# Rescheduling of the sync engine's DMA queue: a longer peeled start, a shorter look-ahead for main loads, earlier first stores and a new order of loads and stores within a step

A Trainium2 kernel in raw Bass, reviewed for correctness before it was run.

## The reference

~~~python
import numpy as np
import jax
import jax.numpy as jnp
def _softmax(x, axis=-1):
    return jax.nn.softmax(x, axis=axis)
def _gelu(x):
    return jax.nn.gelu(x, approximate=True)
def _silu(x):
    return jax.nn.silu(x)
def _sigmoid(x):
    return jax.nn.sigmoid(x)
def _layernorm(x, axis=-1, eps=1e-5):
    m = jnp.mean(x, axis=axis, keepdims=True)
    v = jnp.var(x, axis=axis, keepdims=True)
    return (x - m) / jnp.sqrt(v + eps)
def _scatter_add(tgt, idx, src, axis=0):
    return tgt.at[idx].add(src)
def _segment_sum(src, seg, n):
    return jax.ops.segment_sum(src, seg, n)
kernel_name = 'mk_conv_seq_d1_conv_nchw256_86b073'
def setup_inputs(seed: int = 0):
    np.random.seed(seed)
    _w = jnp.asarray
    def _rec_inputs():
        import jax
        import jax.numpy as jnp
        _gk = jax.random.key(seed)
        x = -0.0002091 + 1 * jax.random.normal(jax.random.fold_in(_gk, 1), (32, 256, 56, 56), jnp.float32)
        return x
    x = _rec_inputs()
    def _L0_conv_setup():
        import jax, jax.numpy as jnp
        import numpy as np
        EPS = 1e-05
        @jax.custom_vjp
        def binarize(x):
            return jnp.where(x >= 0, 1.0, -1.0).astype(x.dtype)
        def _bin_fwd(x):
            return (binarize(x), x)
        def _bin_bwd(x, g):
            return (g * (jnp.abs(x) <= 1.0).astype(g.dtype),)
        binarize.defvjp(_bin_fwd, _bin_bwd)
        def bconv3x3(x, w, stride=1):
            bx = binarize(x)
            bw = binarize(w)
            return jax.lax.conv_general_dilated(bx, bw, window_strides=(stride, stride), padding=[(1, 1), (1, 1)], dimension_numbers=('NCHW', 'OIHW', 'NCHW'))
        def bn(x, gamma, beta, mean, var):
            inv = gamma / jnp.sqrt(var + EPS)
            return x * inv[None, :, None, None] + (beta - mean * inv)[None, :, None, None]
        def channel_shuffle(x, groups=2):
            b, c, h, w = x.shape
            x = x.reshape(b, groups, c // groups, h, w)
            x = jnp.transpose(x, (0, 2, 1, 3, 4))
            return x.reshape(b, c, h, w)
        def hardtanh(x):
            return jnp.clip(x, -1.0, 1.0)
        key = jax.random.key(seed)
        ks = jax.random.split(key, 13)
        P = 128
        inp = {'x': jax.random.normal(ks[0], (32, 2 * P, 56, 56), jnp.float32), 'w1': jax.random.normal(ks[1], (P, P, 3, 3), jnp.float32) * 0.05, 'w2': jax.random.normal(ks[2], (P, P, 3, 3), jnp.float32) * 0.05, 'bn1_gamma': jax.random.uniform(ks[3], (P,), jnp.float32, 0.5, 1.5), 'bn1_beta': jax.random.normal(ks[4], (P,), jnp.float32) * 0.1, 'bn1_mean': jax.random.normal(ks[5], (P,), jnp.float32), 'bn1_var': jax.random.uniform(ks[6], (P,), jnp.float32, 0.5, 1.5), 'bn2_gamma': jax.random.uniform(ks[7], (P,), jnp.float32, 0.5, 1.5), 'bn2_beta': jax.random.normal(ks[8], (P,), jnp.float32) * 0.1, 'bn2_mean': jax.random.normal(ks[9], (P,), jnp.float32), 'bn2_var': jax.random.uniform(ks[10], (P,), jnp.float32, 0.5, 1.5), 'move0_bias': jax.random.normal(ks[11], (P,), jnp.float32) * 0.01, 'move1_bias': jax.random.normal(ks[12], (P,), jnp.float32) * 0.01}
        return inp
    _L0_conv_all = _L0_conv_setup()
    _L0_conv_in = {k: v for k, v in _L0_conv_all.items() if k in ('w1', 'w2', 'bn1_gamma', 'bn1_beta', 'bn1_mean', 'bn1_var', 'bn2_gamma', 'bn2_beta', 'bn2_mean', 'bn2_var', 'move0_bias', 'move1_bias', )}
    del _L0_conv_all
    return {
        "x": x,
        "L0_conv_w1": _L0_conv_in["w1"],
        "L0_conv_w2": _L0_conv_in["w2"],
        "L0_conv_bn1_gamma": _L0_conv_in["bn1_gamma"],
        "L0_conv_bn1_beta": _L0_conv_in["bn1_beta"],
        "L0_conv_bn1_mean": _L0_conv_in["bn1_mean"],
        "L0_conv_bn1_var": _L0_conv_in["bn1_var"],
        "L0_conv_bn2_gamma": _L0_conv_in["bn2_gamma"],
        "L0_conv_bn2_beta": _L0_conv_in["bn2_beta"],
        "L0_conv_bn2_mean": _L0_conv_in["bn2_mean"],
        "L0_conv_bn2_var": _L0_conv_in["bn2_var"],
        "L0_conv_move0_bias": _L0_conv_in["move0_bias"],
        "L0_conv_move1_bias": _L0_conv_in["move1_bias"],
    }
def reference(x, L0_conv_w1, L0_conv_w2, L0_conv_bn1_gamma, L0_conv_bn1_beta, L0_conv_bn1_mean, L0_conv_bn1_var, L0_conv_bn2_gamma, L0_conv_bn2_beta, L0_conv_bn2_mean, L0_conv_bn2_var, L0_conv_move0_bias, L0_conv_move1_bias):
    import jax
    import jax.numpy as jnp
    def _L0_conv_ref(x, w1, w2, bn1_gamma, bn1_beta, bn1_mean, bn1_var, bn2_gamma, bn2_beta, bn2_mean, bn2_var, move0_bias, move1_bias):
        import jax, jax.numpy as jnp
        import numpy as np
        EPS = 1e-05
        @jax.custom_vjp
        def binarize(x):
            return jnp.where(x >= 0, 1.0, -1.0).astype(x.dtype)
        def _bin_fwd(x):
            return (binarize(x), x)
        def _bin_bwd(x, g):
            return (g * (jnp.abs(x) <= 1.0).astype(g.dtype),)
        binarize.defvjp(_bin_fwd, _bin_bwd)
        def bconv3x3(x, w, stride=1):
            bx = binarize(x)
            bw = binarize(w)
            return jax.lax.conv_general_dilated(bx, bw, window_strides=(stride, stride), padding=[(1, 1), (1, 1)], dimension_numbers=('NCHW', 'OIHW', 'NCHW'))
        def bn(x, gamma, beta, mean, var):
            inv = gamma / jnp.sqrt(var + EPS)
            return x * inv[None, :, None, None] + (beta - mean * inv)[None, :, None, None]
        def channel_shuffle(x, groups=2):
            b, c, h, w = x.shape
            x = x.reshape(b, groups, c // groups, h, w)
            x = jnp.transpose(x, (0, 2, 1, 3, 4))
            return x.reshape(b, c, h, w)
        def hardtanh(x):
            return jnp.clip(x, -1.0, 1.0)
        P = w1.shape[0]
        x_act, x_idle = (x[:, :P], x[:, P:])
        residual = x_act
        out = bn(bconv3x3(x_act, w1, stride=1), bn1_gamma, bn1_beta, bn1_mean, bn1_var)
        out = hardtanh(out + residual)
        x_idle = x_idle + move0_bias[None, :, None, None]
        out = channel_shuffle(jnp.concatenate([out, x_idle], axis=1))
        x_act2, x_idle2 = (out[:, :P], out[:, P:])
        residual = x_act2
        out = bn(bconv3x3(x_act2, w2, stride=1), bn2_gamma, bn2_beta, bn2_mean, bn2_var)
        out = hardtanh(out + residual)
        x_idle2 = x_idle2 + move1_bias[None, :, None, None]
        out = channel_shuffle(jnp.concatenate([out, x_idle2], axis=1))
        return out
    def _gn(v, G=32, eps=1e-5):
        B_, C_, H_, W_ = v.shape
        g = v.reshape(B_, G, C_ // G, H_, W_)
        m = jnp.mean(g, axis=(2, 3, 4), keepdims=True)
        s = jnp.var(g, axis=(2, 3, 4), keepdims=True)
        return ((g - m) / jnp.sqrt(s + eps)).reshape(v.shape)
    def _ln_c(v, eps=1e-6):
        m = jnp.mean(v, axis=1, keepdims=True)
        s = jnp.var(v, axis=1, keepdims=True)
        return (v - m) / jnp.sqrt(s + eps)
    def _ln_t(v, eps=1e-5):
        m = jnp.mean(v, axis=-1, keepdims=True)
        s = jnp.var(v, axis=-1, keepdims=True)
        return (v - m) / jnp.sqrt(s + eps)
    def _to_tokens(v):
        B_, C_, H_, W_ = v.shape
        return v.reshape(B_, C_, H_ * W_).transpose(0, 2, 1)
    def _from_tokens(t, like):
        B_, C_, H_, W_ = like.shape
        return t.transpose(0, 2, 1).reshape(B_, C_, H_, W_)
    x = _L0_conv_ref(x, L0_conv_w1, L0_conv_w2, L0_conv_bn1_gamma, L0_conv_bn1_beta, L0_conv_bn1_mean, L0_conv_bn1_var, L0_conv_bn2_gamma, L0_conv_bn2_beta, L0_conv_bn2_mean, L0_conv_bn2_var, L0_conv_move0_bias, L0_conv_move1_bias)
    return x
_drawn_inputs = setup_inputs
def setup_inputs(seed=0):
    import zlib
    import numpy as np
    out = dict(_drawn_inputs(seed))
    spreads = {}
    factors = {'L0_conv_bn2_beta': 4.816, 'L0_conv_bn2_var': 2.829, 'L0_conv_move1_bias': 8.0}
    for name, (base, spread) in spreads.items():
        noise = np.random.default_rng([zlib.crc32(name.encode()), seed]).standard_normal(out[name].shape)
        drawn = base * np.exp(spread * noise) if base else spread * noise
        out[name] = jnp.asarray(drawn.astype(out[name].dtype))
    for name, factor in factors.items():
        out[name] = (out[name] * factor).astype(out[name].dtype)
    return out
~~~

## The kernel before

This version passed the check below.

~~~python
import concourse.bass as bass
from concourse import mybir
from contextlib import ExitStack
IMAGES = 32
P = 128
HALF = P // 2
SIDE = 56
PIX = SIDE * SIDE
TAPS = 9
EPS = 1e-5
RADIX = 2047.0
ROUNDER = 1.5 * 2.0 ** 23
HROWS = SIDE // 2
VROWS = HROWS + 2
PITCH = SIDE + 2
CHUNK_ROWS = 7
CHUNKS = HROWS // CHUNK_ROWS
CHUNK = CHUNK_ROWS * SIDE
BANK = 512
HPIX = HROWS * SIDE
MAIN_SLOTS = 8
SIDE_SLOTS = 4
AHEAD = 3
AHEAD_AT_START = 5
GAMMA, BETA, MEAN, VAR, MOVE0, MOVE1 = 0, 2, 4, 6, 8, 9
def steps(fori, unroll, head, turns, count=IMAGES + 3):
    for c in range(head):
        yield 0, c
    with fori(0, turns) as it:
        for c in range(head, head + unroll):
            yield it, c
    for c in range(head, count - unroll * turns):
        yield turns, c
def image(it, c, unroll=MAIN_SLOTS):
    if isinstance(it, int) and not 0 <= unroll * it + c < IMAGES:
        return None
    return it * unroll + c
def main_slot(it, c):
    return c % MAIN_SLOTS, it + c // MAIN_SLOTS
def is_last(n):
    return isinstance(n, int) and n == IMAGES - 1
def in_halves(n):
    return isinstance(n, int) and n >= IMAGES - 2
def ended(n, half=0):
    return n + 1 + half + (n - (IMAGES - 2) if in_halves(n) else 0)
def buffers(k, n):
    if k == 1 and isinstance(n, int) and n == IMAGES - 2:
        return 0, IMAGES
    if k == 1 and is_last(n):
        return 1, IMAGES - 2
    return k, n
def side_slot(it, c):
    return c % SIDE_SLOTS, it * (MAIN_SLOTS // SIDE_SLOTS) + c // SIDE_SLOTS
def binary_block(nc, x, w1, w2, params, out):
    fp32, fp16 = mybir.dt.float32, mybir.dt.float16
    ALU, ACT = mybir.AluOpType, mybir.ActivationFunctionType
    ctx = ExitStack()
    with ctx:
        def sb(name, shape, dt):
            return ctx.enter_context(nc.sbuf_tensor(name, shape, dt))
        def sem(name):
            return ctx.enter_context(nc.semaphore(name))
        main = [sb(f"main{s}", [P, PIX], fp32) for s in range(MAIN_SLOTS)]
        side = [sb(f"side{s}", [P, PIX], fp32) for s in range(SIDE_SLOTS)]
        upper = [sb(f"upper{k}", [P, VROWS * SIDE], fp16) for k in (1, 2)]
        lower = [sb(f"lower{k}", [P, VROWS * SIDE], fp16) for k in (1, 2)]
        packed = [sb(f"packed{k}", [P, 2 + VROWS * PITCH + 2], fp16) for k in (1, 2)]
        rounded = [sb(f"rounded{k}", [P, HPIX], fp32) for k in (1, 2)]
        low_conv = [sb(f"low_conv{k}", [P, HPIX], fp16) for k in (1, 2)]
        signs = [sb(f"signs{k}", [P, TAPS * P], fp16) for k in (1, 2)]
        unpack = sb("unpack", [P, P], fp16)
        par = sb("par", [P, 10], fp32)
        t = sb("t", [P, 32], fp32)
        conv = [ctx.enter_context(nc.psum_tensor(f"conv{k}", [P, CHUNKS * BANK], fp32)) for k in (1, 2)]
        raw_w = [main[MAIN_SLOTS - 1][:, k * TAPS * P:(k + 1) * TAPS * P] for k in (0, 1)]
        sv, ss, sr, sq, inv = (t[:, 2 * k:2 * k + 2] for k in range(5))
        bias, gain, low, high = (t[:, 2 * k:2 * k + 2] for k in range(5, 9))
        shift = t[:, 18:19]
        thresh = t[:, 19:20]
        side_add = t[:, 20:21]
        mean_inv = t[:, 22:24]
        clip_bias = t[:, 24:26]
        s_par = sem("s_par")
        s_w = [sem(f"s_w{k}") for k in (1, 2)]
        s_var = sem("s_var")
        s_sqrt = sem("s_sqrt")
        s_chain = sem("s_chain")
        s_params = sem("s_params")
        s_unpack0 = sem("s_unpack0")
        s_unpack = sem("s_unpack")
        s_signs = [sem(f"s_signs{k}") for k in (1, 2)]
        act_in = [sem(f"act_in{s}") for s in range(MAIN_SLOTS)]
        mix_in = [sem(f"mix_in{s}") for s in range(MAIN_SLOTS)]
        main_out = [sem(f"main_out{s}") for s in range(MAIN_SLOTS)]
        side_in = [sem(f"side_in{s}") for s in range(SIDE_SLOTS)]
        side_out = [sem(f"side_out{s}") for s in range(SIDE_SLOTS)]
        upper_ready = [sem(f"upper_ready{k}") for k in (1, 2)]
        lower_ready = [sem(f"lower_ready{k}") for k in (1, 2)]
        packed_ready = [sem(f"packed_ready{k}") for k in (1, 2)]
        conv_ready = [sem(f"conv_ready{k}") for k in (1, 2)]
        rounded_ready = [sem(f"rounded_ready{k}") for k in (1, 2)]
        low_ready = [sem(f"low_ready{k}") for k in (1, 2)]
        up_ready = [sem(f"up_ready{k}") for k in (1, 2)]
        low_summed = [sem(f"low_summed{k}") for k in (1, 2)]
        up_summed = [sem(f"up_summed{k}") for k in (1, 2)]
        clipped = [sem(f"clipped{k}") for k in (1, 2)]
        moved = sem("moved")
        side_added = sem("side_added")
        out_final = sem("out_final")
        def rows(tile, first, count, pitch=SIDE):
            return tile[:, first * pitch:(first + count) * pitch]
        def bank_view(k):
            return conv[k][:, :].rearrange("p (c n) -> p c n", n=BANK)[:, :, 0:CHUNK]
        def chunk_view(ap):
            return ap.rearrange("p (c n) -> p c n", n=CHUNK)
        block = ctx.enter_context(nc.Block())
        @block.sync
        def _(sp):
            sp.dma_start(par[:, :], params).then_inc(s_par, 16)
            def channels(n, first, count):
                return x[bass.ds(n, 1), first:first + count, :].rearrange("a p n -> (a p) n")
            def load_act(it, c, reused=True):
                slot, turn = main_slot(it, c)
                if reused:
                    sp.wait_ge(main_out[slot], turn * 32)
                sp.dma_start(main[slot][:, :], channels(image(it, c), 0, P)).then_inc(act_in[slot], 16)
            def load_side(it, c, reused=True):
                slot, turn = side_slot(it, c)
                if reused:
                    sp.wait_ge(side_out[slot], turn * 32)
                sp.dma_start(side[slot][0:HALF, :], channels(image(it, c), P + HALF, HALF)).then_inc(side_in[slot], 16)
            def load_mix(it, c):
                slot, turn = main_slot(it, c)
                sp.wait_ge(moved, image(it, c) + 1)
                sp.dma_start(main[slot][HALF:P, :], channels(image(it, c), P, HALF)).then_inc(mix_in[slot], 16)
            def store(n, tile, first, channel, done, row=0, count=SIDE):
                pixels = slice(row * SIDE, (row + count) * SIDE)
                dst = out[bass.ds(n, 1), :, channel, pixels].rearrange("a j n -> (a j) n")
                sp.dma_start(dst, tile[first:first + HALF, pixels]).then_inc(done, 16)
            sp.dma_start(raw_w[0], w1).then_inc(s_w[0], 16)
            load_act(0, 0, reused=False)
            sp.dma_start(raw_w[1], w2).then_inc(s_w[1], 16)
            for c in range(1, 6):
                load_act(0, c, reused=False)
                if c <= 3:
                    load_side(0, c - 1, reused=False)
            for it, c in steps(sp.Fori, MAIN_SLOTS, head=5, turns=3, count=IMAGES + 4):
                peeled = isinstance(it, int) and it == 0
                leaving, done = image(it, c - 1), image(it, c - 4)
                def mix_f():
                    if leaving is not None:
                        load_mix(it, c - 1)
                def act():
                    for a in ({0: (), 1: (6,), 2: (7,), 3: (), 4: ()}[c] if peeled else (c + 3,)):
                        if image(it, a) is not None:
                            if peeled and a == MAIN_SLOTS - 1:
                                sp.wait_ge(s_signs[0], 1)
                                sp.wait_ge(s_signs[1], 1)
                            load_act(it, a, reused=not peeled or a >= MAIN_SLOTS)
                def side_load():
                    for a in ({0: (), 1: (3,), 2: (4,), 3: (5,), 4: (6,)}[c] if peeled else (c + 2,)):
                        if image(it, a) is not None:
                            load_side(it, a, reused=not peeled or a >= SIDE_SLOTS)
                def hi():
                    if leaving is not None:
                        slot = side_slot(it, c - 1)[0]
                        store(leaving, side[slot], HALF, 1, side_out[slot])
                def out_():
                    if done is not None:
                        slot = main_slot(it, c - 4)[0]
                        parts = ((HROWS, HROWS), (0, HROWS)) if in_halves(done) else ((0, SIDE),)
                        for part, (row, count) in enumerate(parts):
                            sp.wait_ge(out_final, ended(done, part))
                            store(done, main[slot], HALF, 2, main_out[slot], row, count)
                            store(done, main[slot], 0, 0, main_out[slot], row, count)
                def lo():
                    if leaving is not None:
                        slot = side_slot(it, c - 1)[0]
                        sp.wait_ge(side_added, leaving + 1)
                        store(leaving, side[slot], 0, 3, side_out[slot])
                for f in 'mshlao':
                    dict(m=mix_f,a=act,s=side_load,h=hi,o=out_,l=lo)[f]()
            for s in range(SIDE_SLOTS):
                sp.wait_ge(side_out[s], 32 * (IMAGES // SIDE_SLOTS))
            for s in range(MAIN_SLOTS):
                sp.wait_ge(main_out[s], 32 * (IMAGES // MAIN_SLOTS + in_halves(IMAGES - MAIN_SLOTS + s)))
        @block.vector
        def _(dve):
            links = [0]
            def link(ins):
                links[0] += 1
                ins.then_inc(s_chain, 1)
                dve.wait_ge(s_chain, links[0])
            def take_upper(k, src, thr, n, reused=True):
                if reused:
                    dve.wait_ge(packed_ready[k], n)
                nc.vector.tensor_scalar(rows(upper[k], 1, HROWS + 1), rows(src, 0, HROWS + 1), thr, (RADIX + 1) / 2,
                                        ALU.is_ge, ALU.subtract).then_inc(upper_ready[k], 1)
            def take_lower(k, src, thr, n, reused=True):
                if reused:
                    dve.wait_ge(packed_ready[k], n)
                nc.vector.tensor_scalar(rows(lower[k], 0, HROWS + 1), rows(src, HROWS - 1, HROWS + 1), thr, RADIX,
                                        ALU.is_ge, ALU.mult).then_inc(lower_ready[k], 1)
            def pack(k, n, reused=True):
                b, users = buffers(k, n)
                dve.wait_ge(upper_ready[k], n + 1)
                dve.wait_ge(lower_ready[k], n + 1)
                if reused:
                    dve.wait_ge(conv_ready[b], users)
                inner = packed[b][:, 2:2 + VROWS * PITCH].rearrange("p (r c) -> p r c", c=PITCH)[:, :, 0:SIDE]
                nc.vector.tensor_tensor(inner, upper[k][:, :].rearrange("p (r c) -> p r c", c=SIDE),
                                        lower[k][:, :].rearrange("p (r c) -> p r c", c=SIDE),
                                        ALU.add).then_inc(packed_ready[k], 1)
            def sum_low(k, tile, n):
                dve.wait_ge(low_ready[k], n + 1)
                nc.vector.scalar_tensor_tensor(out=rows(tile, HROWS, HROWS), in0=low_conv[buffers(k, n)[0]][:, :],
                                               scalar=gain[:, k:k + 1], in1=rows(tile, HROWS, HROWS),
                                               op0=ALU.mult, op1=ALU.add).then_inc(low_summed[k], 1)
            def sum_up(k, tile, n):
                dve.wait_ge(up_ready[k], n + 1)
                x_up = chunk_view(rows(tile, 0, HROWS))
                nc.vector.scalar_tensor_tensor(out=x_up, in0=bank_view(buffers(k, n)[0]), scalar=gain[:, k:k + 1], in1=x_up,
                                               op0=ALU.mult, op1=ALU.add).then_inc(up_summed[k], 1)
            def clip(k, part, *sums):
                for summed, n in sums:
                    dve.wait_ge(summed[k], n + 1)
                nc.vector.tensor_scalar(part, part, high[:, k:k + 1], low[:, k:k + 1],
                                        ALU.min, ALU.max).then_inc(clipped[k], 1)
            for k in (0, 1):
                nc.vector.memset(rows(upper[k], 0, 1), -RADIX / 2)
                nc.vector.memset(rows(lower[k], VROWS - 1, 1), RADIX / 2)
                ins = nc.vector.memset(packed[k][:, :], 0.0)
            link(ins)
            dve.wait_ge(s_par, 16)
            nc.vector.tensor_scalar(sv, par[:, VAR:VAR + 2], EPS, None, ALU.add).then_inc(s_var, 1)
            dve.wait_ge(s_sqrt, 1)
            link(nc.vector.reciprocal(sr, ss))
            link(nc.vector.tensor_tensor(sq, sv, sr, ALU.mult))
            link(nc.vector.tensor_tensor(sr, ss, sq, ALU.add))
            link(nc.vector.tensor_scalar(sq, sr, 0.5, None, ALU.mult))
            link(nc.vector.reciprocal(sr, sq))
            link(nc.vector.tensor_tensor(inv, par[:, GAMMA:GAMMA + 2], sr, ALU.mult))
            link(nc.vector.tensor_tensor(mean_inv, par[:, MEAN:MEAN + 2], inv, ALU.mult))
            link(nc.vector.tensor_tensor(bias, par[:, BETA:BETA + 2], mean_inv, ALU.subtract))
            link(nc.vector.tensor_scalar(gain, inv, 2.0, None, ALU.mult))
            link(nc.vector.tensor_copy(shift[0:HALF, :], bias[0:HALF, 0:1]))
            link(nc.vector.tensor_copy(shift[HALF:P, :], par[HALF:P, MOVE0:MOVE0 + 1]))
            link(nc.vector.tensor_scalar(thresh, shift, -1.0, None, ALU.mult))
            link(nc.vector.tensor_copy(clip_bias[:, 0:1], bias[:, 0:1]))
            link(nc.vector.tensor_tensor(clip_bias[:, 1:2], bias[:, 1:2], shift, ALU.add))
            link(nc.vector.tensor_scalar(low, clip_bias, -1.0, -1.0, ALU.mult, ALU.add))
            link(nc.vector.tensor_scalar(high, clip_bias, -1.0, 1.0, ALU.mult, ALU.add))
            link(nc.vector.tensor_tensor(side_add[0:HALF, :], par[0:HALF, MOVE0:MOVE0 + 1],
                                         par[0:HALF, MOVE1:MOVE1 + 1], ALU.add))
            nc.vector.tensor_tensor(side_add[HALF:P, :], bias[HALF:P, 0:1], par[HALF:P, MOVE1:MOVE1 + 1],
                                    ALU.add).then_inc(s_params, 1)
            dve.wait_ge(s_params, 1)
            def take_signs(k):
                dve.wait_ge(s_w[k], 16)
                link(nc.vector.tensor_scalar(signs[k][:, :], raw_w[k], 0.0, 2.0, ALU.is_ge, ALU.mult))
                nc.vector.tensor_scalar(signs[k][:, :], signs[k][:, :], 1.0, None, ALU.subtract).then_inc(s_signs[k], 1)
            take_signs(0)
            dve.wait_ge(act_in[0], 16)
            take_upper(0, main[0], 0.0, 0, reused=False)
            take_lower(0, main[0], 0.0, 0, reused=False)
            pack(0, 0, reused=False)
            take_signs(1)
            for it, c in steps(dve.Fori, MAIN_SLOTS, head=4, turns=3):
                now, leaving, before, last, ahead = (image(it, c + d) for d in (0, -1, -2, -3, 1))
                if before is not None:
                    slot, turn = main_slot(it, c - 2)
                    dve.wait_ge(mix_in[slot], turn * 16 + 16)
                    dve.wait_ge(clipped[0], before + 1)
                    take_upper(1, main[slot], thresh, before, reused=last is not None)
                if leaving is not None:
                    clip(0, main[main_slot(it, c - 1)[0]][:, :], (low_summed, leaving), (up_summed, leaving))
                if before is not None:
                    take_lower(1, main[slot], thresh, before, reused=last is not None)
                if ahead is not None:
                    slot, turn = main_slot(it, c + 1)
                    dve.wait_ge(act_in[slot], turn * 16 + 16)
                    take_upper(0, main[slot], 0.0, ahead)
                if before is not None:
                    pack(1, before, reused=last is not None)
                if last is not None:
                    tile = main[main_slot(it, c - 3)[0]]
                    if in_halves(last):
                        sum_low(1, tile, last)
                        clip(1, rows(tile, HROWS, HROWS), (low_summed, last))
                        sum_up(1, tile, last)
                        clip(1, rows(tile, 0, HROWS), (up_summed, last))
                        continue
                    sum_up(1, tile, last)
                    sum_low(1, tile, last)
                if ahead is not None:
                    take_lower(0, main[slot], 0.0, ahead)
                if last is not None:
                    clip(1, tile[:, :], (low_summed, last), (up_summed, last))
                if ahead is not None:
                    pack(0, ahead)
                if now is not None:
                    tile = main[main_slot(it, c)[0]]
                    sum_up(0, tile, now)
                    sum_low(0, tile, now)
        @block.tensor
        def _(pe):
            def taps(k, n, first, count):
                b = buffers(k, n)[0]
                for tap in range(first, first + count):
                    kh, kw = divmod(tap, 3)
                    for chunk in range(CHUNKS):
                        at = 2 + (chunk * CHUNK_ROWS + kh) * PITCH + kw - 1
                        window = packed[b][:, at:at + CHUNK_ROWS * PITCH].rearrange("p (r c) -> p r c", c=PITCH)
                        ins = nc.tensor.matmul(conv[b][:, chunk * BANK:chunk * BANK + CHUNK],
                                               signs[k][:, tap * P:(tap + 1) * P], window[:, :, 0:SIDE],
                                               start=(tap == 0), stop=(tap == TAPS - 1))
                return ins
            def take_off(k, n):
                b = buffers(k, n)[0]
                pe.wait_ge(low_ready[k], n + 1)
                for chunk in range(CHUNKS):
                    ins = nc.tensor.matmul(conv[b][:, chunk * BANK:chunk * BANK + CHUNK], unpack[:, :],
                                           low_conv[b][:, chunk * CHUNK:(chunk + 1) * CHUNK],
                                           start=False, stop=True, skip_group_check=True)
                ins.then_inc(up_ready[k], 1)
            pe.wait_ge(s_signs[0], 1)
            pe.wait_ge(s_signs[1], 1)
            pe.wait_ge(s_unpack, 1)
            for it, c in steps(pe.Fori, 1, head=3, turns=IMAGES - 3):
                now, before, last = (image(it, c - d, 1) for d in (0, 2, 3))
                if now is not None:
                    pe.wait_ge(packed_ready[0], now + 1)
                    if not isinstance(now, int) or now > 0:
                        pe.wait_ge(up_summed[0], now)
                    taps(0, now, 0, 5)
                if last is not None and not is_last(before):
                    take_off(1, last)
                if now is not None:
                    taps(0, now, 5, TAPS - 5).then_inc(conv_ready[0], 1)
                if before is not None:
                    pe.wait_ge(packed_ready[1], before + 1)
                    if last is not None:
                        b, users = buffers(1, before)
                        pe.wait_ge(up_summed[b], users)
                    taps(1, before, 0, 4)
                if now is not None:
                    take_off(0, now)
                if is_last(before):
                    take_off(1, last)
                if before is not None:
                    taps(1, before, 4, TAPS - 4).then_inc(conv_ready[1], 1)
        @block.scalar
        def _(act_engine):
            act_engine.wait_ge(s_var, 1)
            nc.scalar.activation(ss, sv, ACT.Sqrt).then_inc(s_sqrt, 1)
            act_engine.wait_ge(s_params, 1)
            def round_low(k, n):
                act_engine.wait_ge(conv_ready[k], n + 1)
                b = buffers(k, n)[0]
                nc.scalar.activation(chunk_view(rounded[b][:, :]), bank_view(b), ACT.Copy, bias=ROUNDER,
                                     scale=1.0 / RADIX).then_inc(rounded_ready[k], 1)
            def narrow_low(k, n, reused):
                act_engine.wait_ge(rounded_ready[k], n + 1)
                b, users = buffers(k, n)
                if reused:
                    act_engine.wait_ge(low_summed[b], users)
                    act_engine.wait_ge(up_ready[b], users)
                nc.scalar.activation(low_conv[b][:, :], rounded[b][:, :], ACT.Copy, bias=-ROUNDER,
                                     scale=1.0).then_inc(low_ready[k], 1)
            for it, c in steps(act_engine.Fori, MAIN_SLOTS, head=4, turns=3):
                now, leaving, before, last = (image(it, c - d) for d in (0, 1, 2, 3))
                if leaving is not None:
                    slot, turn = side_slot(it, c - 1)
                    tile = main[main_slot(it, c - 1)[0]]
                    act_engine.wait_ge(side_in[slot], turn * 16 + 16)
                    act_engine.wait_ge(clipped[0], leaving + 1)
                    nc.scalar.activation(side[slot][HALF:P, :], tile[HALF:P, :], ACT.Identity,
                                         bias=side_add[HALF:P, :]).then_inc(moved, 1)
                if now is not None:
                    round_low(0, now)
                    narrow_low(0, now, reused=not isinstance(now, int) or now > 0)
                if leaving is not None:
                    nc.scalar.activation(side[slot][0:HALF, :], side[slot][0:HALF, :], ACT.Identity,
                                         bias=side_add[0:HALF, :]).then_inc(side_added, 1)
                if last is not None:
                    tile = main[main_slot(it, c - 3)[0]]
                    parts = (rows(tile, HROWS, HROWS), rows(tile, 0, HROWS)) if in_halves(last) else (tile[:, :],)
                    for part, done in enumerate(parts):
                        if part == 1 and is_last(before):
                            round_low(1, before)
                            narrow_low(1, before, reused=True)
                        act_engine.wait_ge(clipped[1], ended(last, part))
                        nc.scalar.activation(done, done, ACT.Identity,
                                             bias=clip_bias[:, 1:2]).then_inc(out_final, 1)
                if before is not None and not is_last(before):
                    round_low(1, before)
                    narrow_low(1, before, reused=last is not None)
        @block.gpsimd
        def _(pool):
            nc.gpsimd.memset(unpack[:, :], 0.0).then_inc(s_unpack0, 1)
            pool.wait_ge(s_unpack0, 1)
            nc.gpsimd.affine_select(out=unpack[:, :], in_=unpack[:, :], compare_op=ALU.not_equal, fill=-RADIX,
                                    base=0, pattern=[[-1, P]], channel_multiplier=1).then_inc(s_unpack, 1)
def kernel(x, L0_conv_w1, L0_conv_w2, L0_conv_bn1_gamma, L0_conv_bn1_beta, L0_conv_bn1_mean, L0_conv_bn1_var,
           L0_conv_bn2_gamma, L0_conv_bn2_beta, L0_conv_bn2_mean, L0_conv_bn2_var, L0_conv_move0_bias,
           L0_conv_move1_bias):
    import numpy as np
    import concourse.bacc as bacc
    from concourse.bass_utils import run_bass_kernel_spmd
    even, odd = np.arange(0, P, 2), np.arange(1, P, 2)
    order = np.concatenate([even, odd])
    a = [np.asarray(v) for v in (L0_conv_bn1_gamma, L0_conv_bn2_gamma, L0_conv_bn1_beta, L0_conv_bn2_beta,
                                 L0_conv_bn1_mean, L0_conv_bn2_mean, L0_conv_bn1_var, L0_conv_bn2_var)]
    for k in (1, 3, 5, 7):
        a[k] = a[k][order]
    move0, move1 = np.asarray(L0_conv_move0_bias), np.asarray(L0_conv_move1_bias)
    a += [np.concatenate([move0[HALF:], move0[:HALF]]), move1[np.concatenate([odd, even])]]
    arrays = {
        "x": np.ascontiguousarray(np.asarray(x)).reshape(IMAGES, 2 * P, PIX),
        "w1": np.ascontiguousarray(np.asarray(L0_conv_w1).transpose(1, 2, 3, 0)).reshape(P, TAPS * P),
        "w2": np.ascontiguousarray(np.asarray(L0_conv_w2)[order][:, order].transpose(1, 2, 3, 0)).reshape(P, TAPS * P),
        "params": np.ascontiguousarray(np.stack(a, axis=1)),
    }
    nc = bacc.Bacc("TRN2", target_bir_lowering=False, num_devices=1)
    aps = {n: nc.dram_tensor(n, v.shape, mybir.dt.float32, kind="ExternalInput").ap() for n, v in arrays.items()}
    out = nc.dram_tensor("out", (IMAGES, HALF, 4, PIX), mybir.dt.float32, kind="ExternalOutput").ap()
    binary_block(nc, aps["x"], aps["w1"], aps["w2"], aps["params"], out)
    r = run_bass_kernel_spmd(nc, [arrays], core_ids=[0])
    return r.results[0]["out"].reshape(IMAGES, 2 * P, SIDE, SIDE)
~~~

## The change

The sync engine issues every load and store of the image pipeline. The change peels six steps instead of five, stores images 0 and 1 one step earlier than the steady schedule would, and spreads loads 6 and 7 over the start. In the steady loop it loads main image n+2 instead of n+3 and issues that load right after the mix load. A main load then waits on stores issued two steps earlier, so the queue should stall less on slots still being drained. Arithmetic, buffers and the other four engines stay as they were.

~~~diff
--- before.py
+++ after.py
@@ -143,23 +143,23 @@
             for c in range(1, 6):
                 load_act(0, c, reused=False)
                 if c <= 3:
                     load_side(0, c - 1, reused=False)
-            for it, c in steps(sp.Fori, MAIN_SLOTS, head=5, turns=3, count=IMAGES + 4):
+            for it, c in steps(sp.Fori, MAIN_SLOTS, head=6, turns=3, count=IMAGES + 4):
                 peeled = isinstance(it, int) and it == 0
                 leaving, done = image(it, c - 1), image(it, c - 4)
                 def mix_f():
                     if leaving is not None:
                         load_mix(it, c - 1)
                 def act():
-                    for a in ({0: (), 1: (6,), 2: (7,), 3: (), 4: ()}[c] if peeled else (c + 3,)):
+                    for a in ({0: (), 1: (6,), 2: (), 3: (7,), 4: (), 5: ()}[c] if peeled else (c + 2,)):
                         if image(it, a) is not None:
                             if peeled and a == MAIN_SLOTS - 1:
                                 sp.wait_ge(s_signs[0], 1)
                                 sp.wait_ge(s_signs[1], 1)
                             load_act(it, a, reused=not peeled or a >= MAIN_SLOTS)
                 def side_load():
-                    for a in ({0: (), 1: (3,), 2: (4,), 3: (5,), 4: (6,)}[c] if peeled else (c + 2,)):
+                    for a in ({0: (), 1: (3,), 2: (4,), 3: (5,), 4: (6,), 5: (7,)}[c] if peeled else (c + 2,)):
                         if image(it, a) is not None:
                             load_side(it, a, reused=not peeled or a >= SIDE_SLOTS)
                 def hi():
                     if leaving is not None:
@@ -177,9 +177,21 @@
                     if leaving is not None:
                         slot = side_slot(it, c - 1)[0]
                         sp.wait_ge(side_added, leaving + 1)
                         store(leaving, side[slot], 0, 3, side_out[slot])
-                for f in 'mshlao':
+                if peeled:
+                    done = None
+                    for a in [(), (), (), (), (), ()][c]:
+                        sp.wait_ge(out_final, a + 1)
+                        store(a, main[a], HALF, 2, main_out[a])
+                        store(a, main[a], 0, 0, main_out[a])
+                for f in (['', 'msahl', 'msahl', 'msahlO', 'msahlO', 'msahl'][c] if peeled else 'mashlo'):
+                    if f == 'O':
+                        a = c - 3
+                        sp.wait_ge(out_final, a + 1)
+                        store(a, main[a], HALF, 2, main_out[a])
+                        store(a, main[a], 0, 0, main_out[a])
+                        continue
                     dict(m=mix_f,a=act,s=side_load,h=hi,o=out_,l=lo)[f]()
             for s in range(SIDE_SLOTS):
                 sp.wait_ge(side_out[s], 32 * (IMAGES // SIDE_SLOTS))
             for s in range(MAIN_SLOTS):
~~~

## The check

The check is the build for the chip, then a run in the instruction-level simulator with its race detector on. The run must end, and the outputs must be finite and agree with the reference within bounds. The ways it can end:

A. it passes
B. a data race: two accesses to the same memory (SBUF, PSUM or DRAM) that nothing orders, a PSUM bank conflict among them
C. a semaphore race: a wait that different increments can meet, or an increment or clear that is not ordered with a wait and can change what the wait sees
D. deadlock or hang: instructions wait on each other for ever, whether the build finds the cycle, the simulator stops, or the run times out
E. NaN or inf turns up in an output or on the way
F. wrong values: finite, but they differ from the reference by more than the check allows
G. a read of memory that was never written or still holds another tile's data, or an access out of bounds
H. the build refuses the kernel: no space, an operand or instruction that the hardware rules do not allow, or a check of the builder such as low-precision accumulation
I. the chip stops the program with an error

## The review, before the run

Only the sync engine's program changes. The risks are a skipped or doubled image, a wait that its own queue blocks, and a slot refilled too early.

**Step coverage.** `steps(..., head=6, turns=3, count=IMAGES + 4)` yields steps 0–5, then 6–29 (c = 6..13, three turns), then 30–35 (it = 3, c = 6..11). The peeled lists and dictionaries have entries for c = 0..5.

- Main loads: 0–5 before the loop, 6 at c=1, 7 at c=3, then `(c + 2,)` gives 8..31. The tail's first candidate is 32, which `image` turns into None.
- Side loads: 0–2 before the loop, 3..7 at c=1..5, then 8..31.
- Mix loads and side stores: leaving = 0..4 in the peel, 5..28 in the loop, 29..31 in the tail.
- Main stores: `'O'` at c=3 and c=4 stores images 0 and 1. Step 5 stores none. The loop's `image(it, c - 4)` gives 2..25 and the tail 26..31. Each appears once, and 30 and 31 still reach `out_` as ints, so they are split in halves.

The empty string at c=0 drops nothing, since step 0 had no work. The loop `for a in [(), ...][c]` is empty. Setting `done = None` affects only `out_`, which the peel never calls. `a` is local in `act` and `side_load`, so the outer `a = c - 3` does not disturb them.

**Main slot reuse.** At step n the load of n+2 waits for `main_out[slot] >= turn*32`, that is, both stores of image n-6. Load 8 at step 6 needs image 0, stored at step 3. Load 9 needs image 1, stored at step 4. Load 10 at step 8 needs image 2, stored at step 6. Putting `a` ahead of `o` is therefore safe. The stores wait on `out_final`, which follows the last compute access to the tile.

**raw_w in main[7].** Load 7 still waits for both `s_signs`, now at c=3.

**Side slots.** Load n+2 waits on both stores of image n-2, issued in step n-1. At c=5 load 7 waits for `side_out[3] >= 32`, issued at c=4. At step 6 load 8 waits for 64, from images 0 and 4. ScalarE's write to the upper half is ordered by `side_in`, which follows that wait. `hi` still follows the `moved` wait in `mix_f`, and `m` stays first.

**Deadlock, the place of least trust.** The early `sp.wait_ge(out_final, a + 1)` could block what its producer needs.

- At step 3, `out_final >= 1` needs ScalarE step 3 and VectorE step 3. The latter needs `mix_in[1]` (sync step 2) and `act_in[4]` (preloaded).
- PE step 3 takes `packed_ready[0] >= 4` from VectorE step 2 and `low_ready[1] >= 1` from ScalarE step 2. ScalarE step 3 needs `side_in[2]`, preloaded.
- At step 4, `out_final >= 2` needs VectorE step 4: `mix_in[2]` from sync step 3, issued before that step's `O`, and `act_in[5]`, preloaded. `side_in[3]` came at step 1.
- VectorE steps 5 and 6 need images 6 and 7, loaded at sync steps 1 and 3.

In steady state VectorE step n+1 needs `act_in` of image n+2 and `mix_in` of n-1, both issued first in sync step n. The mix wait needs only VectorE and ScalarE step n, which rest on sync step n-1. `lo` needs ScalarE step n up to `side_added`, and `out_` needs ScalarE step n-1. No cycle. The load has one step less lead, which can cost time only.

**Semaphore counts.** Each `main_out` gets 32 per image, or 64 for images 30 and 31, which are split in halves. The final waits are 128, or 160 for slots 6 and 7, matching eight or ten stores. `side_out` ends at 256 from 16 stores. No later increment can meet an earlier wait, since a slot's next stores follow its refill, which follows that wait.

**Shapes, banks, numerics.** Every access pattern, PSUM access and operation is as in the passing version. `store` with an int index was already used in the tail.

Chances: A 95%, B 1%, C 1%, D 2%, E 0.2%, F 0.4%, G 0.2%, H 0.1%, I 0.1%.

Forecast: A.

## The result

The version passed the check.

## An earlier try

An earlier version of this change failed with a data race:

~~~text
RaceCondition: Single-core race (core 0)
WRITE(side0) without proper synchronization with prior op READ(side0) that updates side_out0 to 16, but this WRITE only waited on side_out0 >= 0. The prior op is SDMA packets on HWDGE queue of SP (qSPDynamicHW) engines 0,1,2,3,4,5,6,7,8,9,10,11,12,13,14,15 (#13 on engine 0).
Prior Instruction I-65 :  SP DMACopy out=[dt.float32@out_set+3136:[[12544, 64], [1, 3136]]] in=[dt.float32@side0_set+200704:[[3136, 64], [1, 3136]]] queue=qSPDynamicHW mode=Copy oob_is_err=True cce_op=AluOpType.bypass single_packet=False ant_dge_precooked=False  update:S[side_out0]+=16
Current Instruction I-1516 : ACT Activation wait:S[clipped1]>=1 out=[dt.float32@side0_set+200704:[[3136, 64], [1, 3136]]] in=[dt.float32@main0_set+200704:[[3136, 64], [1, 3136]], dt.float32@t_set+2068:[[32, 64], [1, 1]], 1, 0] func=ActivationFunctionType.Identity  update:S[moved]++1
~~~

From that version to this one:

~~~diff
--- before.py
+++ after.py
@@ -184,7 +184,7 @@
                         sp.wait_ge(out_final, a + 1)
                         store(a, main[a], HALF, 2, main_out[a])
                         store(a, main[a], 0, 0, main_out[a])
-                for f in (['', 'ahms', 'msahl', 'msahlO', 'msahlO', 'msahl'][c] if peeled else 'omashl'):
+                for f in (['', 'msahl', 'msahl', 'msahlO', 'msahlO', 'msahl'][c] if peeled else 'mashlo'):
                     if f == 'O':
                         a = c - 3
                         sp.wait_ge(out_final, a + 1)
~~~

## Which parts matter

Each of these was run through the same check:

- the change without its part at lines 147 to 147 (from `for it, c in steps(sp.Fori, MAIN_SLOTS, head=5, turns=3, count=IMAGES `) of the kernel before: failed with a data race ("RaceCondition: Single-core race (core 0) / WRITE(out) without proper synchronization with prior op WRITE(out) that updates main_out1 to 16, but this WRITE only waited on main_out1 >= 0. Both are SDMA packets (numbered per (queue, engine) ring, over the whole run, in the order their producers registered them): prior is packets on HWDGE queue of SP (qSPDynamicHW) engines 0,1,2,3,4,5,6,7,8,9,10,11,12,13,14,15 (#32 on engine 0); current is packets on HWDGE queue of SP (qSPDynamicHW) engines 0,1,2,3,4,5,6,7,8,9,10,11,12,13,14,15 (#39 on engine 0): same ring (")
- the change without its part at lines 181 to 181 (from `for f in 'mshlao':`) of the kernel before: passed the check

## Why

Only the sync engine's program changed, so the version needs at least four things to stay true. Each image must be loaded and stored once. Each refill of a slot must follow the last use of what the slot held. Each store must follow the work it carries out. No wait of the sync engine may hold back something its producer needs.

**The seam between the peeled steps and the loop.** With `head=6` the peel covers c = 0..5 and the loop starts at c = 6, where `image(it, c - 4)` is 2. The two `'O'` entries, at c = 3 and c = 4, store images 0 and 1. Main loads meet the same way: 7 at c = 3, then `(c + 2,)` begins at 8.

The run with the `steps(...)` line left as it was shows how thin this is. With `head=5` the loop starts at c = 5, where `c - 4` is 1, although `'O'` at c = 4 had stored image 1. The detector reported two writes of `out`, the first one raising `main_out1` to 16, and nothing ordering them. By the same count main load 7 would also be issued twice; the printed report does not mention that.

**The side store and `moved`.** `hi` has no wait of its own. It reads `side[slot][HALF:P]`, which ScalarE writes and signals on `moved`. The only wait that covers it is `sp.wait_ge(moved, image(it, c) + 1)` inside `load_mix`, earlier in the same step. Every non-empty order string in the final version puts `m` before `h`.

The earlier try had `'ahms'` at c = 1, so `h` ran before `m`. Its report fits exactly:
- The prior read is of `side0` at 200704 = 64 × 3136, the upper half. It goes to `out` at 3136, which is channel 1 of image 0.
- The current write is the ScalarE move for image 0, waiting on `clipped1` >= 1.

The store had been queued before its data existed. The same string also lacked `l`, so image 0's `lo` store was never issued. Side load 4 would then wait for `side_out[0]` at 32 with only 16 ever coming (not run by itself).

That try's steady order was `'omashl'`, changed in the same edit. It also has `m` before `h`, and the report is about image 0. No run tells whether `'omashl'` would pass alone (not run).

**Refilling a main slot.** At step n the load of image n+2 waits for `main_out[slot]` to reach `turn * 32`. That means both stores of image n-6, issued at step n-2 or, for images 0 and 1, at step n-3. Hence `a` may stand before `o`. A look-ahead of `c + 4` with `a` before `o` would wait on a store that comes later in the same queue and hang (not run).

**Refilling a side slot.** Load n+2 waits for both stores of image n-2, issued at step n-1. ScalarE's next write to the upper half waits for `side_in` of that load, so it too follows the old stores.

**The early `out_final` waits.** At step 3 the producer needs `mix_in[1]`, issued at sync step 2, and preloaded tiles. At step 4 it needs `mix_in[2]`, issued in step 3 ahead of that step's `O`. At these two waits the queue therefore does not withhold what it waits for.

The run with the old order line `'mshlao'` restored, and so without the early stores, also passed. There `out_` stores images 0 and 1 at c = 4 and c = 5, and the loop again starts at 2. So, as far as the runs show, correctness depends on the seam and on `m` before `h`, not on the early stores or on placing `a` early.

**Not settled.** No timing is shown, so whether the change is faster is open. The dictionaries of main and side loads were not run separately.

## On a chip

The pass shows the order to be sound in the simulator; nothing shown was run or timed on a chip, so the gain from the new order is open. The Trainium skill's page "DMA: Bandwidth & Descriptors" says that DMAs on one queue are not ordered in completion and that only the full semaphore count proves landing. The code respects this: a slot's two stores share one `main_out`, and the next load on that slot waits for all of their increments.

## The review in hindsight

The forecast was right. Two of its steps are tested by the other runs, which bear both out. "`hi` still follows the `moved` wait in `mix_f`, and `m` stays first" names the very order whose absence made the earlier try race. The store count, "The loop's `image(it, c - 4)` gives 2..25 … Each appears once", is the check that the run with `head=5` fails, because image 1 is then stored twice.

One flaw is the ranking. The review put its least trust in deadlock and gave the `moved` ordering a single clause under side slots. Both failures shown for neighbouring versions are data races, one at that clause and one at the seam. A line saying that `hi` carries no wait of its own, and so depends on `m` standing before it in the string, would have marked the fragile place. The deadlock trace itself was sound.

## What to carry to other kernels

When a queue's operations are reordered, list for each one which wait covers it. An operation without its own wait may borrow one from an earlier neighbour, and moving it ahead of that neighbour can then be a race, as `h` before `m` was. When some work moves into peeled steps, count the last index done in the peel and the first index done in the loop for every load and store; with the old `head` one image was stored twice. Check also that each order string still contains every operation that its step has to do.
